# A change to a kernel

A Trainium2 kernel in Tile for eight cores. Each change is traced through the code before it is run; then its result is given, and at the end why.

## The inputs

From the reference program:

~~~python
kernel_name = 'mk_xattn_ffn_d1_seqx_r2_7ed6f2'
~~~

The reference program's inputs, by name, type and shape, before any split over the cores:

~~~text
x: bfloat16 [16, 224, 512]
ctx_1024: bfloat16 [16, 750, 512]
L0_xattn_Wq: bfloat16 [512, 512]
L0_xattn_Wk: bfloat16 [512, 512]
L0_xattn_Wv: bfloat16 [512, 512]
L0_xattn_Wo: bfloat16 [512, 512]
L0_ffn_W_sw: bfloat16 [512, 8]
L0_ffn_b_sw: bfloat16 [8]
L0_ffn_W1: bfloat16 [8, 512, 2048]
L0_ffn_b1: bfloat16 [8, 2048]
L0_ffn_W2: bfloat16 [8, 2048, 512]
L0_ffn_b2: bfloat16 [8, 512]
~~~

## The kernel

This version passes the check below.

~~~python
import concourse.bass as bass
from concourse import mybir
from concourse.replica_groups import get_cc_xor_peer_info
BF = mybir.dt.bfloat16
F32 = mybir.dt.float32
I32 = mybir.dt.int32
U32 = mybir.dt.uint32
ACT = mybir.ActivationFunctionType
ALU = mybir.AluOpType
ENG = mybir.EngineType
R8 = ("core_a", "core_b", "hbm")
D = 512
NB = 2
L = 224
ST = 6
SK = 125
TT = 4
TP = 112
NT = 32
FF = 2048
E = 8
DW = D // 2
ROW = DW + 2
CR = 1504
CN = (128, 128, 128, 64)
UN = (128, 192, 128)
NQ = 7
GROUPS = [list(range(8))]
def input_shard_spec():
    return {
        "x": (R8, None, None),
        "ctx_1024": (R8, None, None),
        "L0_ffn_W1": (R8, None, None),
        "L0_ffn_b1": (R8, None),
        "L0_ffn_W2": (R8, None, None),
        "L0_ffn_b2": (R8, None),
    }
def kernel(tc, ins, outs):
    nc = tc.nc
    out = outs[0].rearrange("b l d -> (b l) d")
    x = ins["x"].rearrange("b l d -> (b l) d")
    ctx = ins["ctx_1024"].rearrange("b s d -> (b s) d")
    wd = {n: ins["L0_xattn_W" + n] for n in "kqvo"}
    wsw = ins["L0_ffn_W_sw"]
    bsw = ins["L0_ffn_b_sw"]
    w1 = ins["L0_ffn_W1"].rearrange("e d f -> (e d) f")
    b1 = ins["L0_ffn_b1"].rearrange("e f -> (e f)")
    w2 = ins["L0_ffn_W2"].rearrange("e f d -> (e f) d")
    b2 = ins["L0_ffn_b2"]
    xr = nc.dram_tensor("xr", [E, TT, TP, ROW], I32)
    with (
        tc.sbuf_pool(name="const", bufs=1) as cp,
        tc.sbuf_pool(name="work", bufs=3) as wp,
        tc.psum_pool(name="ps_big", bufs=3) as pb,
        tc.psum_pool(name="ps_small", bufs=2) as psm,
    ):
        rcnt = cp.tile([2 * E, E], BF, name="rcnt")
        ridx = cp.tile([128, E, 4], F32, name="ridx")
        idx_all = cp.tile([128, E, 4], I32, name="idx_all")
        y0_all = cp.tile([TP, E, 2, D], BF, name="y0_all")
        rows_all = [cp.tile([128, E // 2, D], BF, name="rows_all%d" % q) for q in range(NQ)]
        with tc.manual_schedule(engines={ENG.PE, ENG.Activation, ENG.DVE, ENG.Pool}):
            body = _body(tc, nc, cp, wp, pb, psm, out, x, ctx, wd, wsw, bsw, w1, b1, w2, b2, xr, rcnt, ridx, idx_all, y0_all, rows_all)
            next(body)
            with tc.collective(
                replica_groups=GROUPS,
                shared_outs=[xr[:, :, :, :], rcnt[:], ridx[:], idx_all[:], y0_all[:]] + [r[:] for r in rows_all],
                sems=7 + NQ,
            ) as cc:
                for _ in (cc, None):
                    try:
                        body.send(_)
                    except StopIteration:
                        break
def _body(tc, nc, cp, wp, pb, psm, out, x, ctx, wd, wsw, bsw, w1, b1, w2, b2, xr, rcnt, ridx, idx_all, y0_all, rows_all):
    V, S, P, G = nc.vector, nc.scalar, nc.tensor, nc.gpsimd
    pid = nc.vector.partition_id()
    pid_sp = nc.sync.partition_id()
    def to_rank0(dst, src, sem, acquire):
        for arm in tc.SwitchCoreId([ENG.Pool]):
            rank = arm.logical % 8
            masks = {r: get_cc_xor_peer_info(arm.logical - rank + r, r, node_id_4=arm.node_id_4) for r in range(8)}
            to = masks[rank]
            cc.remote_dma(dst(rank), src, remote_sem=sem, pid=to.peer_pid, routing_id=to.peer_routing_id, dma_engine_mask=to.peer_dma_mask)
            if rank == 0:
                cc.wait_inc(sem, sum(m.peer_dma_mask.bit_count() for m in masks.values()), acquire=acquire)
    early_cm = tc.sbuf_pool(name="early", bufs=1)
    ep = early_cm.__enter__()
    wT = {n: cp.tile([128, 4, D], BF, name="wT_" + n) for n in "kqvo"}
    ctxT_ = ep.tile([128, 4, CR], BF, name="ctxT")
    ctxT = ctxT_[:, :, :NB * ST * SK].rearrange("p i (b t s) -> p i b t s", b=NB, t=ST)
    ctx_end = ep.tile([128, 4, 16], BF, name="ctx_end")
    def load_wT(n, m0, m1):
        nc.sync.dma_start_transpose(out=wT[n][:, :, m0 * 128:m1 * 128], in_=wd[n][m0 * 128:m1 * 128, :])
    def load_ctxT(r0, r1):
        nc.sync.dma_start_transpose(out=ctxT_[:, :, r0:r1], in_=ctx[r0:r1, :])
    x_sb = cp.tile([TP, TT, D], BF, name="x_sb")
    x_v = x.rearrange("(j p) d -> p j d", p=TP)
    nc.scalar.dma_start(out=x_sb[:, 0:2], in_=x_v[:, 0:2])
    load_wT("k", 0, 1)
    load_ctxT(0, 384)
    load_wT("q", 0, 1)
    load_ctxT(384, 752)
    nc.scalar.dma_start(out=x_sb[:, 2:4], in_=x_v[:, 2:4])
    load_wT("v", 0, 4)
    load_wT("k", 1, 4)
    load_wT("q", 1, 4)
    load_ctxT(752, 1488)
    nc.sync.dma_start_transpose(out=ctx_end[:], in_=ctx[NB * ST * SK - 16:, :])
    load_wT("o", 0, 4)
    wsw_sb = cp.tile([128, 4, E], BF, name="wsw_sb")
    nc.sync.dma_start(out=wsw_sb[:], in_=wsw.rearrange("(k p) e -> p k e", p=128))
    bsw_sb = cp.tile([TP, E], BF, name="bsw_sb")
    nc.sync.dma_start(out=bsw_sb[:], in_=bsw[:].partition_broadcast(TP))
    b1_sb = cp.tile([16, 128], BF, name="b1_sb")
    nc.sync.dma_start(out=b1_sb[:], in_=b1.rearrange("(t p) -> t p", p=128))
    b2_sb = cp.tile([128, D], BF, name="b2_sb")
    nc.sync.dma_start(out=b2_sb[:], in_=b2[0, :].partition_broadcast(128))
    w1_sb = cp.tile([128, 4, FF], BF, name="w1_sb")
    nc.sync.dma_start(out=w1_sb[:], in_=w1.rearrange("(k p) f -> p k f", p=128))
    w2_sb = cp.tile([128, 16, D], BF, name="w2_sb")
    nc.sync.dma_start(out=w2_sb[:], in_=w2.rearrange("(k p) d -> p k d", p=128))
    ident = cp.tile([128, 128], BF, name="ident")
    ones = cp.tile([128, 128], BF, name="ones")
    G.memset(ones[:], 1.0)
    G.affine_select(out=ident[:], in_=ones[:], pattern=[[1, 128]], compare_op=ALU.is_equal, fill=0.0, base=0, channel_multiplier=-1)
    mhalf = cp.tile([128, 1], F32, name="mhalf")
    G.memset(mhalf[:], -0.5)
    tri = cp.tile([128, 128], BF, name="tri")
    G.affine_select(out=tri[:], in_=ones[:], pattern=[[1, 128]], compare_op=ALU.is_ge, fill=0.0, base=0, channel_multiplier=-1)
    warm = cp.tile([1, 1], F32, name="warm")
    S.activation(out=warm[:], in_=mhalf[:1], func=ACT.Sigmoid)
    def late_consts():
        c = {}
        c["iota_e"] = cp.tile([TP, E], U32, name="iota_e")
        G.iota(c["iota_e"][:], pattern=[[1, E]], base=0, channel_multiplier=0)
        c["iota_s"] = cp.tile([TP, 448], BF, name="iota_s")
        G.iota(c["iota_s"][:], pattern=[[1, 448]], base=-224, channel_multiplier=0, allow_small_or_imprecise_dtypes=True)
        c["zero"] = cp.tile([128, 4 * 2 * E], BF, name="zero")
        G.memset(c["zero"][:], 0.0)
        c["row_p"] = cp.tile([TP, 1], F32, name="row_p")
        G.iota(c["row_p"][:], pattern=[[0, 1]], base=0, channel_multiplier=1, allow_small_or_imprecise_dtypes=True)
        tab = cp.tile([TP, NT], F32, name="tab")
        G.iota(tab[:], pattern=[[TP, NT]], base=TP, channel_multiplier=0, allow_small_or_imprecise_dtypes=True)
        c["row_t"] = cp.tile([TP, TT], F32, name="row_t")
        c["tab"] = tab
        low = cp.tile([2 * E, E], BF, name="low")
        G.memset(low[:], 1.0)
        G.affine_select(out=low[:], in_=low[:], pattern=[[2, E]], compare_op=ALU.is_ge, fill=0.0, base=-1, channel_multiplier=-1)
        c["lower"] = cp.tile([2 * E, TP], BF, name="lower")
        c["low"] = low
        c["pick"] = cp.tile([TP, 2, 2], BF, name="pick")
        G.memset(c["pick"][:], 0.0)
        for h in range(2):
            G.memset(c["pick"][:, h, h:h + 1], 1.0)
        for g in xg:
            G.memset(g[:], 0)
        for q in range(NQ):
            G.memset(rows_all[q][:].rearrange("p r d -> p (r d)").bitcast(F32), 0.0)
        return c
    xg = [cp.tile([128, ROW], I32, name="xg%d" % u) for u in range(4)]
    xnT = cp.tile([128, 4, TT, TP], BF, name="xnT")
    kT = ep.tile([128, 4, NB, ST, SK], BF, name="kT")
    v_sb = ep.tile([SK, NB, ST, D], BF, name="v_sb")
    qT = cp.tile([128, 4, NB, L], BF, name="qT")
    oT = cp.tile([128, 4, NB, L], BF, name="oT")
    def copy_v(o, i):
        V.tensor_copy(out=o, in_=i)
    def copy_s(o, i):
        S.copy(out=o, in_=i)
    def copy_g(o, i):
        G.tensor_copy(out=o, in_=i)
    def small(shape, dt, name):
        return psm.tile(shape, dt, name=name, tag="small")
    def big(shape, dt, name):
        return pb.tile(shape, dt, name=name, tag="big")
    def ln_stats(src, n, nm):
        st = wp.tile([128, 6], F32, name="st_" + nm, tag="st", bufs=4)
        V.bn_stats(out=st[:n], in_=src)
        mv = wp.tile([128, 2], F32, name="mv_" + nm, tag="mv", bufs=4)
        V.bn_aggr(out=mv[:n], in_=st[:n])
        ve = wp.tile([128, 1], F32, name="ve_" + nm, tag="ve", bufs=4)
        V.tensor_scalar(out=ve[:n], in0=mv[:n, 1:2], scalar1=1e-5, scalar2=None, op0=ALU.add)
        rs = wp.tile([128, 1], F32, name="rs_" + nm, tag="rs", bufs=4)
        G.tensor_tensor(out=rs[:n], in0=ve[:n], in1=mhalf[:n], op=ALU.pow)
        return mv, ve, rs
    def transpose_rows(dst, src, n, alloc=small, cp_=copy_v):
        ps = alloc([128, 4, 128], BF, "ps_r")
        for i in range(4):
            P.transpose(ps[:, i, :n], src[:, i * 128:(i + 1) * 128], ident[:n, :n])
        cp_(dst, ps[:, :, :n])
    xln = {}
    def x_stats(j):
        xln[j] = ln_stats(x_sb[:, j], TP, "x")
    def x_norm(j):
        mv, _, rs = xln.pop(j)
        xn = wp.tile([TP, D], BF, name="xn", tag="row", bufs=3)
        V.tensor_scalar(out=xn[:], in0=x_sb[:, j], scalar1=mv[:TP, 0:1], scalar2=rs[:TP], op0=ALU.subtract, op1=ALU.mult)
        xln[j] = xn
    def x_t(j, alloc=small, cp_=copy_v):
        transpose_rows(xnT[:, :, j, :], xln.pop(j), TP, alloc, cp_)
    def proj_k(b, m, hf, alloc=small, cp_=copy_v):
        ps = alloc([128, 3 * SK], F32, "ps_k")
        for i in range(4):
            P.matmul(ps[:], lhsT=wT["k"][:, i, m * 128:(m + 1) * 128], rhs=ctxT[:, i, b, hf * 3:hf * 3 + 3, :], start=(i == 0), stop=(i == 3))
        cp_(kT[:, m, b, hf * 3:hf * 3 + 3, :], ps[:])
    def proj_v(b, t, alloc=small):
        ps = alloc([SK, D], F32, "ps_v")
        for i in range(4):
            P.matmul(ps[:], lhsT=ctxT[:, i, b, t, :], rhs=wT["v"][:, i, :], start=(i == 0), stop=(i == 3))
        copy_v(v_sb[:, b, t, :], ps[:])
    def proj_q(m, b, alloc=small, cp_=copy_v):
        ps = alloc([128, L], F32, "ps_q")
        for i in range(4):
            P.matmul(ps[:], lhsT=wT["q"][:, i, m * 128:(m + 1) * 128], rhs=xnT[:, i, 2 * b:2 * b + 2, :], start=(i == 0), stop=(i == 3))
        cp_(qT[:, m, b], ps[:])
    pts = {}
    def scores(g):
        b, m, tp = g // 12, (g % 12) // 3, g % 3
        scs = [big([SK, 2, 512], F32, "sc") for _ in range(2)]
        for t2 in range(2):
            for hh in range(4):
                P.matmul(
                    scs[hh // 2][:, hh % 2, t2 * L:(t2 + 1) * L],
                    lhsT=kT[hh * 32:(hh + 1) * 32, m, b, tp * 2 + t2, :],
                    rhs=qT[hh * 32:(hh + 1) * 32, m, b, :],
                    start=True, stop=True,
                )
        pts[g] = []
        for hp in range(2):
            pt = wp.tile([SK, 2, 2, L], BF, name="pt", bufs=12)
            S.activation(out=pt[:].rearrange("p a b l -> p a (b l)"), in_=scs[hp][:, :, :2 * L], func=ACT.Sigmoid, scale=32.0 ** -0.5)
            pts[g].append(pt)
    o_ps = {}
    def av(g, alloc=small):
        b, m, tp = g // 12, (g % 12) // 3, g % 3
        if tp == 0:
            o_ps[0] = alloc([128, L], F32, "o_ps")
        for t2 in range(2):
            t = tp * 2 + t2
            for hh in range(4):
                P.matmul(
                    o_ps[0][hh * 32:(hh + 1) * 32, :],
                    lhsT=v_sb[:, b, t, m * 128 + hh * 32:m * 128 + (hh + 1) * 32],
                    rhs=pts[g][hh // 2][:, hh % 2, t2, :],
                    start=(t == 0), stop=(t == ST - 1),
                )
        del pts[g]
        if tp == 2:
            copy_v(oT[:, m, b, :], o_ps[0][:])
    x1f = cp.tile([TP, 2, D], F32, name="x1f")
    xrow = cp.tile([TP, TT, ROW], I32, name="xrow")
    onehot = cp.tile([TP, TT, E], BF, name="onehot")
    y0 = cp.tile([TP, 2, D], BF, name="y0")
    csum = cp.tile([TP, E], F32, name="csum")
    K = {}
    def router_consts():
        ps = small([TP, E], F32, "ps_c")
        for i in range(4):
            P.matmul(ps[:], lhsT=ones[:, :TP], rhs=wsw_sb[:, i, :], start=(i == 0), stop=(i == 3))
        copy_v(csum[:], ps[:])
    class Half:
        def __init__(self, b):
            self.b = b
            self.x1b = [wp.tile([TP, D], BF, name="x1b", tag="row", bufs=3) for _ in range(2)]
            self.x1T = [wp.tile([128, 4, TP], BF, name="x1T", bufs=2) for _ in range(2)]
            self.mv = cp.tile([TP, 2, 2], F32, name="mv%d" % b)
            self.st = cp.tile([TP, 2, 6], F32, name="st%d" % b)
            self.x1 = [None, None]
        def wo(self, lh, ps, m0, m1):
            if m0 == 0:
                P.matmul(ps, lhsT=ident[:TP, :TP], rhs=x_sb[:, 2 * self.b + lh], start=True, stop=False)
            for m in range(m0, m1):
                P.matmul(ps, lhsT=oT[:, m, self.b, lh * TP:(lh + 1) * TP], rhs=wT["o"][:, m, :], start=False, stop=(m == 3))
        def stats(self, lh, src):
            V.bn_stats(out=self.st[:, lh], in_=src)
        def scales_a(self):
            b, mv = self.b, self.mv
            for lh in range(2):
                V.bn_aggr(out=mv[:, lh], in_=self.st[:, lh])
            self.ve = cp.tile([TP, 2], F32, name="ve%d" % b)
            V.tensor_scalar(out=self.ve[:], in0=mv[:, :, 1], scalar1=1e-5, scalar2=None, op0=ALU.add)
            self.rs = cp.tile([TP, 2], F32, name="rs%d" % b)
            G.tensor_tensor(out=self.rs[:], in0=self.ve[:], in1=mhalf[:TP, 0:1].to_broadcast([TP, 2]), op=ALU.pow)
        def scales_b(self):
            b, mv = self.b, self.mv
            meta = xrow[:, 2 * b:2 * b + 2, DW:].bitcast(F32)
            V.tensor_copy(out=meta[:, :, 1], in_=mv[:, :, 0])
            t0 = cp.tile([TP, 2, E], F32, name="t0%d" % b)
            V.tensor_tensor(out=t0[:], in0=csum[:].unsqueeze(1).to_broadcast([TP, 2, E]), in1=mv[:, :, 0:1].to_broadcast([TP, 2, E]), op=ALU.mult)
            V.tensor_tensor(out=meta[:, :, 0], in0=self.ve[:], in1=self.rs[:], op=ALU.mult)
            t1 = cp.tile([TP, 2, E], F32, name="t1%d" % b)
            V.tensor_tensor(out=t1[:], in0=bsw_sb[:].unsqueeze(1).to_broadcast([TP, 2, E]), in1=meta[:, :, 0:1].to_broadcast([TP, 2, E]), op=ALU.mult)
            self.off = cp.tile([TP, 2, E], F32, name="off%d" % b)
            V.tensor_tensor(out=self.off[:], in0=t0[:], in1=t1[:], op=ALU.subtract)
            self.nmr = cp.tile([TP, 2], F32, name="nmr%d" % b)
            V.scalar_tensor_tensor(out=self.nmr[:], in0=mv[:, :, 0], scalar=-1.0, in1=self.rs[:], op0=ALU.mult, op1=ALU.mult)
            self.rs1 = cp.tile([TP, 2], F32, name="rs1%d" % b)
            V.tensor_scalar(out=self.rs1[:], in0=self.rs[:], scalar1=1.0, scalar2=None, op0=ALU.add)
        def norm(self, lh, src, on_act, plus_x):
            dst = y0[:, lh] if plus_x else xrow[:, 2 * self.b + lh, :DW].bitcast(BF)
            scale = (self.rs1 if plus_x else self.rs)[:, lh:lh + 1]
            if on_act:
                S.activation(out=dst, in_=src, func=ACT.Identity, bias=self.nmr[:, lh:lh + 1], scale=scale)
            else:
                G.tensor_scalar(out=dst, in0=src, scalar1=scale, scalar2=self.nmr[:, lh:lh + 1], op0=ALU.mult, op1=ALU.add)
        def transposes(self, lh, alloc, cp_):
            transpose_rows(self.x1T[lh][:], self.x1b[lh], TP, alloc, cp_)
        def logits(self, alloc=small):
            lps = alloc([TP, 2, E], F32, "lps")
            for lh in range(2):
                for i in range(4):
                    P.matmul(lps[:, lh], lhsT=self.x1T[lh][:, i, :], rhs=wsw_sb[:, i, :], start=(i == 0), stop=(i == 3))
            lg = cp.tile([TP, 2, E], F32, name="lg%d" % self.b)
            V.tensor_tensor(out=lg[:], in0=lps[:], in1=self.off[:], op=ALU.subtract)
            mx = cp.tile([TP, 2, 8], F32, name="mx%d" % self.b)
            ix = cp.tile([TP, 2, 8], U32, name="ix%d" % self.b)
            for lh in range(2):
                V.max(out=mx[:, lh], in_=lg[:, lh])
            for lh in range(2):
                V.max_index(out=ix[:, lh], in_max=mx[:, lh], in_values=lg[:, lh])
            V.tensor_tensor(out=onehot[:, 2 * self.b:2 * self.b + 2], in0=K["iota_e"][:].unsqueeze(1).to_broadcast([TP, 2, E]), in1=ix[:, :, 0:1].to_broadcast([TP, 2, E]), op=ALU.is_equal)
        def send(self, lh):
            j = 2 * self.b + lh
            cc.remote_dma_broadcast_einops(xr[:, j], xrow[:, j], remote_sem=cc.sems[self.b], repeat="R p d -> S R p d")
    halves = [None, None]
    def fin0_a(lh):
        if lh == 0:
            halves[0] = Half(0)
        hf = halves[0]
        ps = small([TP, D], F32, "ps_wo")
        hf.wo(lh, ps[:], 0, 4)
        copy_v(x1f[:, lh], ps[:])
        copy_g(hf.x1b[lh][:], x1f[:, lh])
        hf.stats(lh, x1f[:, lh])
    def fin0_b():
        hf = halves[0]
        hf.scales_b()
        for lh in range(2):
            hf.norm(lh, x1f[:, lh], False, True)
        baseline(0)
        for lh in range(2):
            hf.norm(lh, x1f[:, lh], False, False)
            hf.send(lh)
    def baseline(h):
        to_rank0(lambda r: y0_all[:, r], y0[:], cc.sems[5 + NQ + h], [y0_all[:]])
        dst = out.rearrange("(c h j p) d -> h j p c d", c=E, h=NB, j=2)[h]
        for j in range(2):
            for c in (0, 4):
                nc.sync.dma_start(out=dst[j, :, c:c + 4], in_=y0_all[:, c:c + 4, j], cond=(pid_sp == 0))
    def warm_pe(n):
        ps = big([128, D], F32, "ps_warm")
        for _ in range(n):
            P.matmul(ps[:], lhsT=ones[:], rhs=ones[:].unsqueeze(1).to_broadcast([128, 4, 128]), start=True, stop=True)
    warm_pe(6)
    x_stats(0)
    x_stats(1)
    x_norm(0)
    x_norm(1)
    K.update(late_consts())
    cc = yield
    x_t(0, big, copy_v)
    x_t(1, big, copy_v)
    proj_k(0, 0, 0, big, copy_s)
    proj_q(0, 0, big)
    proj_k(0, 0, 1, big, copy_s)
    work = []
    def add(ns, due, f, first=0):
        work.append((ns, due, first, f))
    add(0, 99, lambda: copy_g(ctxT_[:, :, 1488:NB * ST * SK], ctx_end[:, :, 4:]), first=4)
    for j in (2, 3):
        add(0, 99, lambda j=j: x_stats(j), first=j + 1)
        add(0, 99, lambda j=j: x_norm(j), first=j + 3)
    for t in range(2):
        add(1050, 99, lambda t=t: proj_v(0, t))
    for m in range(1, 4):
        due = 3 * m - 2
        add(770, due, lambda m=m: proj_k(0, m, 0))
        add(460, due, lambda m=m: proj_q(m, 0))
        add(770, due, lambda m=m: proj_k(0, m, 1))
        if m == 1:
            for t in range(2, 6):
                add(1050, 4, lambda t=t: proj_v(0, t))
    for j in (2, 3):
        add(240, 10, lambda j=j: x_t(j))
    for m in range(4):
        due = 10 + 3 * m
        add(770, due, lambda m=m: proj_k(1, m, 0))
        add(460, due, lambda m=m: proj_q(m, 1))
        add(770, due, lambda m=m: proj_k(1, m, 1))
        if m == 0:
            add(60, 99, router_consts)
            for lh in range(2):
                add(1300, 12, lambda lh=lh: fin0_a(lh), first=12)
            add(0, 13, lambda: halves[0].scales_a(), first=13)
            add(0, 14, fin0_b, first=14)
            for t in range(6):
                add(1050, 14, lambda t=t: proj_v(1, t))
        if m == 1:
            for lh in range(2):
                add(240, 15, lambda lh=lh: halves[0].transposes(lh, small, copy_v), first=15)
            add(200, 16, lambda: halves[0].logits(), first=16)
    def release():
        V.memset(y0_all[:, :, :, 0:1], 0.0)
        for r in rows_all:
            V.memset(r[:, 0, 0:1], 0.0)
    def own_consts():
        V.tensor_copy(out=K["row_t"][:], in_=K["tab"][:, bass.ds(pid * TT, TT)])
        V.tensor_copy(out=K["lower"][:], in_=K["low"][:, bass.ds(pid, 1)].to_broadcast([2 * E, TP]))
    add(0, 99, own_consts, first=4)
    add(0, 99, release, first=22)
    n_slots = 24
    todo = []
    for g in range(n_slots):
        if g == n_slots - 1:
            while todo[0] < 21:
                av(todo.pop(0))
            h1 = Half(1)
            wps = [small([TP, 512], F32, "wps") for _ in range(2)]
            for lh in range(2):
                h1.wo(lh, wps[lh][:], 0, 3)
        scores(g)
        todo.append(g)
        if g == n_slots - 1:
            break
        if g >= 5 and len(todo) > 3:
            for _ in range(3):
                av(todo.pop(0))
        left = sum(w[0] for w in work)
        budget = left / max(1, n_slots - 2 - g)
        used = 0
        while work:
            k = next((k for k, w in enumerate(work) if w[1] <= g or g == n_slots - 2), None)
            if k is None and used < budget:
                k = next((k for k, w in enumerate(work) if w[2] <= g), None)
            if k is None:
                break
            ns, due, first, f = work.pop(k)
            f()
            used += ns
    assert not work
    warm_pe(4)
    for q in todo:
        av(q, big)
    for lh in range(2):
        h1.wo(lh, wps[lh][:], 3, 4)
    S.activation(out=warm[:], in_=mhalf[:1], func=ACT.Gelu)
    early_cm.__exit__(None, None, None)
    late_cm = tc.sbuf_pool(name="late", bufs=2, reuse_waits="tile")
    lp = late_cm.__enter__()
    for lh in range(2):
        copy_s(h1.x1b[lh][:], wps[lh][:])
        h1.stats(lh, wps[lh][:])
    h1.scales_a()
    for lh in range(2):
        h1.transposes(lh, big, copy_v)
    h1.scales_b()
    h1.logits(big)
    for lh in range(2):
        h1.norm(lh, wps[lh][:], True, False)
    for lh in range(2):
        h1.norm(lh, wps[lh][:], True, True)
    cnt_ps = big([2, E], F32, "cnt_ps")
    for j in range(TT):
        P.matmul(cnt_ps[:], lhsT=K["pick"][:, j // 2, :], rhs=onehot[:, j, :], start=(j == 0), stop=(j == TT - 1))
    cnt = cp.tile([2, E], BF, name="cnt")
    copy_v(cnt[:], cnt_ps[:])
    cc.remote_dma_broadcast_einops(rcnt[:], cnt[:], remote_sem=cc.sems[2], repeat="R h e -> S (R h) e")
    h1.send(0)
    h1.send(1)
    rh = cp.tile([TP, TT, 2, E], BF, name="rh")
    V.tensor_tensor(out=rh[:, :, 0], in0=onehot[:], in1=K["row_t"][:].unsqueeze(2).to_broadcast([TP, TT, E]), op=ALU.mult)
    V.tensor_tensor(out=rh[:, :, 1], in0=onehot[:], in1=K["row_p"][:].unsqueeze(2).to_broadcast([TP, TT, E]), op=ALU.mult)
    cps = big([TP, TT, E], F32, "cps")
    P.matmul(cps[:], lhsT=tri[:TP, :TP], rhs=onehot[:], start=True, stop=False)
    for j in range(1, TT):
        P.matmul(cps[:, j:, :], lhsT=ones[:TP, :TP], rhs=onehot[:, j - 1:j, :].to_broadcast([TP, TT - j, E]), start=False, stop=False)
    cc.wait_inc(cc.sems[2], 16, acquire=[rcnt[:]])
    P.matmul(cps[:], lhsT=K["lower"][:], rhs=rcnt[:].unsqueeze(1).to_broadcast([2 * E, TT, E]), start=False, stop=True)
    ips = big([128, 4, 2, E], F32, "ips")
    P.matmul(ips[:], lhsT=ones[:], rhs=K["zero"][:], start=True, stop=False)
    u = cp.tile([TP, TT, E], F32, name="u")
    V.scalar_tensor_tensor(out=u[:], in0=cps[:], scalar=-225.0, in1=onehot[:], op0=ALU.add, op1=ALU.mult)
    pos = cp.tile([TP, TT], F32, name="pos")
    V.tensor_reduce(out=pos[:], in_=u[:], axis=mybir.AxisListType.X, op=ALU.add)
    for j in range(TT):
        oh = lp.tile([TP, 448], BF, name="oh", bufs=4)
        V.tensor_scalar(out=oh[:], in0=K["iota_s"][:], scalar1=pos[:, j:j + 1], scalar2=None, op0=ALU.is_equal)
        for u in range(4):
            P.matmul(ips[:CN[u], u], lhsT=oh[:, 128 * u:128 * u + CN[u]], rhs=rh[:, j], start=False, stop=False)
    P.matmul(ips[:], lhsT=ones[:], rhs=K["zero"][:], start=False, stop=True)
    mhi = cp.tile([128, 4, E], F32, name="mhi")
    V.tensor_copy(out=mhi[:], in_=ips[:, :, 0])
    midx = cp.tile([128, E, 4], F32, name="midx")
    V.tensor_tensor(out=midx[:].rearrange("p e q -> p q e"), in0=ips[:, :, 1], in1=mhi[:], op=ALU.add)
    warm_pe(16)
    cc.remote_dma_broadcast_einops(ridx[:], midx[:], remote_sem=cc.sems[3], rearrange="R p S q -> S p R q")
    cc.wait_inc(cc.sems[3], 16, acquire=[ridx[:]])
    ia = cp.tile([128, 4], F32, name="ia")
    V.tensor_reduce(out=ia[:], in_=ridx[:].rearrange("p r q -> p q r"), axis=mybir.AxisListType.X, op=ALU.add)
    idx = cp.tile([128, 4], I32, name="idx")
    V.tensor_scalar(out=idx[:], in0=ia[:], scalar1=-float(TP), scalar2=None, op0=ALU.add)
    cc.wait_inc(cc.sems[0], 32, acquire=[xr[:, 0:2]])
    cc.wait_inc(cc.sems[1], 32, acquire=[xr[:, 2:4]])
    xr_rows = xr.rearrange("c j p d -> (c j p) d")
    for u in range(4):
        G.indirect_dma_start(
            out=xg[u][:CN[u]], out_offset=None, in_=xr_rows,
            in_offset=bass.IndirectOffsetOnAxis(ap=idx[:CN[u], u:u + 1].bitcast(U32), axis=0),
            bounds_check=E * TT * TP - 1, oob_is_err=False,
        )
    baseline(1)
    cc.remote_dma_broadcast_einops(idx_all[:], idx[:], remote_sem=cc.sems[4], repeat="R p q -> S p R q")
    cc.wait_inc(cc.sems[4], 16, acquire=[idx_all[:]])
    pair = cp.tile([128, E // 2, 4, 2], I32, name="pair")
    for r in range(2):
        for h in range(2):
            G.tensor_copy(out=pair[64 * r:64 * r + 64, :, :, h], in_=idx_all[64 * h:64 * h + 64, r::2])
    tot_ps = big([1, E], F32, "tot_ps")
    P.matmul(tot_ps[:], lhsT=ones[:2 * E, :1], rhs=rcnt[:], start=True, stop=True)
    tot = cp.tile([1, E], F32, name="tot")
    copy_v(tot[:], tot_ps[:])
    most = cp.tile([1, E // 2], I32, name="most")
    V.tensor_tensor(out=most[:], in0=tot[:, 0::2], in1=tot[:, 1::2], op=ALU.max)
    counts = [nc.values_load(most[:, i:i + 1], engines=[ENG.Pool], min_val=0, max_val=E * TT * TP) for i in range(E // 2)]
    b1T = cp.tile([128, 16], F32, name="b1T")
    b1ps = small([128, 16], BF, "b1ps")
    P.transpose(b1ps[:], b1_sb[:], ident[:16, :16])
    copy_v(b1T[:], b1ps[:])
    gT = [lp.tile([128, 4, UN[u]], BF, name="gT%d" % u, bufs=1) for u in range(3)]
    hT = [lp.tile([128, 16, UN[u]], BF, name="hT%d" % u, bufs=1) for u in range(3)]
    x1g = {}
    def ffn_pre(c):
        n = CN[c]
        ps = small([128, 4, 128], BF, "ps_r")
        for i in range(4):
            P.transpose(ps[:, i, :n], xg[c][:n, :DW].bitcast(BF)[:, i * 128:(i + 1) * 128], ident[:n, :n])
        for u in range(3):
            s0 = sum(UN[:u])
            lo, hi = max(s0, 128 * c), min(s0 + UN[u], 128 * c + n)
            if lo < hi:
                copy_v(gT[u][:, :, lo - s0:hi - s0], ps[:, :, lo - 128 * c:hi - 128 * c])
        mt = xg[c][:, DW:].bitcast(F32)
        xq = lp.tile([128, D], F32, name="xq", bufs=3)
        V.tensor_scalar(out=xq[:n], in0=xg[c][:n, :DW].bitcast(BF), scalar1=mt[:n, 0:1], scalar2=mt[:n, 1:2], op0=ALU.mult, op1=ALU.add)
        V.tensor_tensor(out=xq[:n], in0=xq[:n], in1=b2_sb[:n], op=ALU.add)
        x1g[c] = xq
    def ffn_in(u, f0, f1):
        for f in range(f0, f1):
            ps = big([128, UN[u]], F32, "ps_h")
            for i in range(4):
                P.matmul(ps[:], lhsT=w1_sb[:, i, f * 128:(f + 1) * 128], rhs=gT[u][:, i], start=(i == 0), stop=(i == 3))
            S.activation(out=hT[u][:, f], in_=ps[:], func=ACT.Gelu, bias=b1T[:, f:f + 1])
    def ffn_out(t):
        u = next(u for u in range(3) if 64 * t < sum(UN[:u + 1]))
        s0 = 64 * t - sum(UN[:u])
        blk, r0 = t // 2, 64 * (t % 2)
        ps = small([128, D], F32, "ps_y")
        yq = lp.tile([64, D], BF, name="yq", bufs=4)
        for f in range(16):
            for c in range(2):
                P.matmul(ps[64 * c:64 * c + 64, :256], lhsT=hT[u][:, f, s0:s0 + 64], rhs=w2_sb[:, f, 256 * c:256 * c + 256], start=(f == 0), stop=(f == 15))
        for c in range(2):
            V.tensor_tensor(out=yq[:, 256 * c:256 * c + 256], in0=ps[64 * c:64 * c + 64, :256], in1=x1g[blk][r0:r0 + 64, 256 * c:256 * c + 256], op=ALU.add)
        to_rank0(lambda r: rows_all[t][64 * (r % 2):64 * (r % 2) + 64, r // 2], yq[:], cc.sems[5 + t], [rows_all[t][:]])
    def scatter(t):
        for i in range(E // 2):
            if t == 0:
                scatter_rows(t, i)
            else:
                with tc.If(counts[i] > 64 * t):
                    scatter_rows(t, i)
    def scatter_rows(t, i):
        ins_ = G.indirect_dma_start(
            out=out, out_offset=bass.IndirectOffsetOnAxis(ap=pair[:, i, t // 2, t % 2:t % 2 + 1].bitcast(U32), axis=0),
            in_=rows_all[t][:, i, :], in_offset=None,
            bounds_check=E * TT * TP - 1, oob_is_err=False,
        )
        if scattered:
            tc.declare_no_dep(ins_.ins, group="scatter", reason="scattered rows are disjoint")
        tc.add_to_no_dep_group("scatter", ins_.ins)
        scattered.append(ins_)
    scattered = []
    def finish(t):
        ffn_out(t)
        scatter(t)
    ffn_pre(0)
    ffn_in(0, 0, 16)
    ffn_pre(1)
    ffn_pre(2)
    finish(0)
    ffn_in(1, 0, 8)
    finish(1)
    ffn_in(1, 8, 16)
    ffn_pre(3)
    finish(2)
    ffn_in(2, 0, 4)
    finish(3)
    ffn_in(2, 4, 10)
    finish(4)
    ffn_in(2, 10, 16)
    finish(5)
    finish(6)
    late_cm.__exit__(None, None, None)
~~~

## The check

Each version is built for the chip and then run in the instruction-level simulator with its race detector on. The run must end, and the outputs must be finite and agree with the reference within bounds. A version can fail by a data race, a semaphore race, a deadlock, NaN or inf, wrong values, a read of memory that it has not written, or a refusal by the build. The simulator fills memory that was never written with NaN and refuses most reads of bytes that still belong to an earlier tile. Tile gives a tile its slot at its first write; tiles of one tag take their slots in the order in which the code first writes them, while other ready work may be reordered; a deadlock over slots is found when the kernel is built. The race detector takes semaphore waits and drains, with what follows from them, as order. Queue order serves between TensorE's matmuls and transposes, except in the row-tile case below; on another engine it does not order a compute instruction's write after an earlier compute instruction's read, whatever the distance. It also counts as data races, when nothing orders them, two engines on one PSUM bank and 32-partition quadrant, reads included; two matmuls from different row tiles of one tiling mode into one bank and quadrant; and two Pool instructions in which different Q7 cores both read or both write the same 16 partitions, the cores being counted from each operand's start partition. A wait on an engine's compute instruction covers its earlier compute instructions. Most reads of SBUF or PSUM bytes last written under another tensor's name are refused, padding included.

## Change 1, to the kernel above

~~~diff
--- before.py
+++ after.py
@@ -1,3 +1,4 @@
+import contextlib
 import concourse.bass as bass
 from concourse import mybir
 from concourse.replica_groups import get_cc_xor_peer_info
@@ -21,6 +22,7 @@
 E = 8
 DW = D // 2
 ROW = DW + 2
+LEAD = 9
 CR = 1504
 CN = (128, 128, 128, 64)
 UN = (128, 192, 128)
@@ -67,11 +69,73 @@
                 shared_outs=[xr[:, :, :, :], rcnt[:], ridx[:], idx_all[:], y0_all[:]] + [r[:] for r in rows_all],
                 sems=7 + NQ,
             ) as cc:
-                for _ in (cc, None):
-                    try:
-                        body.send(_)
-                    except StopIteration:
-                        break
+                with contextlib.suppress(StopIteration):
+                    body.send(cc)
+class Plan:
+    SCORES, SIGMOID, LAG = 0.36, 1.6, 0.2
+    def __init__(self):
+        self.items, self.ready = [], {}
+        self.pe = self.dve = self.act = 0.0
+        self.banks = [0.0, 0.0]
+        self.big = [0.0, 0.0, 0.0]
+        self.group = 0
+    def done(self, pe, **ready):
+        self.pe = self.dve = self.act = max(ready.values())
+        self.ready.update(ready)
+    def add(self, f, pe, dve, deps, rank, name):
+        self.items.append((f, pe, dve, deps, rank, name))
+    def start(self, item):
+        f, pe, dve, deps, rank, name = item
+        if any(d not in self.ready for d in deps):
+            return None
+        at = max([self.ready[d] + x for d, x in deps.items()], default=0.0)
+        return max(at, self.banks[-2] if pe else self.dve)
+    def score_start(self):
+        g = self.group
+        if g == 24 or (g >= LEAD and "a%d" % ((g - LEAD) // 3) not in self.ready):
+            return None
+        b, m, tp = g // 12, (g % 12) // 3, g % 3
+        deps = ["k%d%d0" % (b, m), "q%d%d" % (b, m)] + (["k%d%d1" % (b, m)] if tp else [])
+        if any(d not in self.ready for d in deps):
+            return None
+        return max([self.ready[d] for d in deps] + self.big[-3:-1])
+    def run(self, scores):
+        while self.items or self.group < 24:
+            s = self.score_start()
+            best = None
+            for item in self.items:
+                at = self.start(item)
+                if at is None:
+                    continue
+                rank = item[4]
+                if isinstance(rank, tuple):
+                    ahead = rank[1] - self.group // 3
+                    rank = 0 if ahead <= 1 else 2 if ahead == 2 else 4
+                key = (max(0.0, at - self.pe - 0.05), rank)
+                if best is None or key < best[0]:
+                    best = (key, item, at)
+            if s is not None and (best is None or s <= self.pe + 0.05 or s - self.pe < best[0][0]):
+                scores(self.group)
+                self.pe = max(self.pe, s) + self.SCORES
+                for _ in range(2):
+                    self.act = max(self.act, self.pe + self.LAG) + self.SIGMOID / 2
+                    self.big.append(self.act + 0.1)
+                self.ready["s%d" % self.group] = self.act + 0.1
+                self.group += 1
+                continue
+            assert best is not None
+            f, pe, dve, deps, rank, name = best[1]
+            f()
+            self.items.remove(best[1])
+            end = max(best[2], self.pe) + pe if pe else best[2]
+            if pe:
+                self.pe = end
+            if dve:
+                self.dve = max(self.dve, end + (self.LAG if pe else 0.0)) + dve
+                end = self.dve + 0.1
+            self.ready[name] = end
+            if pe:
+                self.banks.append(end)
 def _body(tc, nc, cp, wp, pb, psm, out, x, ctx, wd, wsw, bsw, w1, b1, w2, b2, xr, rcnt, ridx, idx_all, y0_all, rows_all):
     V, S, P, G = nc.vector, nc.scalar, nc.tensor, nc.gpsimd
     pid = nc.vector.partition_id()
@@ -228,7 +292,7 @@
                 )
         pts[g] = []
         for hp in range(2):
-            pt = wp.tile([SK, 2, 2, L], BF, name="pt", bufs=12)
+            pt = wp.tile([SK, 2, 2, L], BF, name="pt", bufs=2 * LEAD)
             S.activation(out=pt[:].rearrange("p a b l -> p a (b l)"), in_=scs[hp][:, :, :2 * L], func=ACT.Sigmoid, scale=32.0 ** -0.5)
             pts[g].append(pt)
     o_ps = {}
@@ -352,7 +416,7 @@
         ps = big([128, D], F32, "ps_warm")
         for _ in range(n):
             P.matmul(ps[:], lhsT=ones[:], rhs=ones[:].unsqueeze(1).to_broadcast([128, 4, 128]), start=True, stop=True)
-    warm_pe(6)
+    warm_pe(11)
     x_stats(0)
     x_stats(1)
     x_norm(0)
@@ -364,42 +428,6 @@
     proj_k(0, 0, 0, big, copy_s)
     proj_q(0, 0, big)
     proj_k(0, 0, 1, big, copy_s)
-    work = []
-    def add(ns, due, f, first=0):
-        work.append((ns, due, first, f))
-    add(0, 99, lambda: copy_g(ctxT_[:, :, 1488:NB * ST * SK], ctx_end[:, :, 4:]), first=4)
-    for j in (2, 3):
-        add(0, 99, lambda j=j: x_stats(j), first=j + 1)
-        add(0, 99, lambda j=j: x_norm(j), first=j + 3)
-    for t in range(2):
-        add(1050, 99, lambda t=t: proj_v(0, t))
-    for m in range(1, 4):
-        due = 3 * m - 2
-        add(770, due, lambda m=m: proj_k(0, m, 0))
-        add(460, due, lambda m=m: proj_q(m, 0))
-        add(770, due, lambda m=m: proj_k(0, m, 1))
-        if m == 1:
-            for t in range(2, 6):
-                add(1050, 4, lambda t=t: proj_v(0, t))
-    for j in (2, 3):
-        add(240, 10, lambda j=j: x_t(j))
-    for m in range(4):
-        due = 10 + 3 * m
-        add(770, due, lambda m=m: proj_k(1, m, 0))
-        add(460, due, lambda m=m: proj_q(m, 1))
-        add(770, due, lambda m=m: proj_k(1, m, 1))
-        if m == 0:
-            add(60, 99, router_consts)
-            for lh in range(2):
-                add(1300, 12, lambda lh=lh: fin0_a(lh), first=12)
-            add(0, 13, lambda: halves[0].scales_a(), first=13)
-            add(0, 14, fin0_b, first=14)
-            for t in range(6):
-                add(1050, 14, lambda t=t: proj_v(1, t))
-        if m == 1:
-            for lh in range(2):
-                add(240, 15, lambda lh=lh: halves[0].transposes(lh, small, copy_v), first=15)
-            add(200, 16, lambda: halves[0].logits(), first=16)
     def release():
         V.memset(y0_all[:, :, :, 0:1], 0.0)
         for r in rows_all:
@@ -407,41 +435,57 @@
     def own_consts():
         V.tensor_copy(out=K["row_t"][:], in_=K["tab"][:, bass.ds(pid * TT, TT)])
         V.tensor_copy(out=K["lower"][:], in_=K["low"][:, bass.ds(pid, 1)].to_broadcast([2 * E, TP]))
-    add(0, 99, own_consts, first=4)
-    add(0, 99, release, first=22)
-    n_slots = 24
-    todo = []
-    for g in range(n_slots):
-        if g == n_slots - 1:
-            while todo[0] < 21:
-                av(todo.pop(0))
-            h1 = Half(1)
-            wps = [small([TP, 512], F32, "wps") for _ in range(2)]
+    plan = Plan()
+    plan.done(7.3, x0=9.3, q00=9.9, k000=9.2, k001=11.2)
+    for j in (2, 3):
+        plan.add(lambda j=j: x_stats(j), 0, 0.75, {}, 2, "xs%d" % j)
+        plan.add(lambda j=j: x_norm(j), 0, 0.35, {"xs%d" % j: 1.0}, 2, "xn%d" % j)
+        plan.add(lambda j=j: x_t(j), 0.28, 0.35, {"xn%d" % j: 0.1}, 2, "x%d" % j)
+    plan.add(lambda: copy_g(ctxT_[:, :, 1488:NB * ST * SK], ctx_end[:, :, 4:]), 0, 0, {}, 2, "ctx1")
+    plan.add(own_consts, 0, 0.3, {}, 5, "own")
+    for b in range(NB):
+        for m in range(4):
+            if b + m:
+                x_dep = {"x2": 0, "x3": 0, "ctx1": 2} if b else {}
+                block = 4 * b + m
+                for hf in range(2):
+                    plan.add(lambda b=b, m=m, hf=hf: proj_k(b, m, hf), 0.78, 0.46, x_dep, ("block", block), "k%d%d%d" % (b, m, hf))
+                    if hf == 0:
+                        plan.add(lambda b=b, m=m: proj_q(m, b), 0.47, 0.3, x_dep, ("block", block), "q%d%d" % (b, m))
+        for t in range(ST):
+            plan.add(lambda b=b, t=t: proj_v(b, t), 1.06, 0.6, {"ctx1": 2} if b else {}, 3 if b else 1, "v%d%d" % (b, t))
+        for m in range(4):
+            k = 4 * b + m
+            if k < 7:
+                deps = {"v%d%d" % (b, t): 0 for t in range(ST)}
+                deps.update(("s%d" % g, 0) for g in range(3 * k, 3 * k + 3))
+                plan.add(lambda k=k: av3(k), 0.82, 0.3, deps, 1, "a%d" % k)
+        if b == 0:
+            plan.add(router_consts, 0.15, 0.1, {}, 5, "rc")
             for lh in range(2):
-                h1.wo(lh, wps[lh][:], 0, 3)
-        scores(g)
-        todo.append(g)
-        if g == n_slots - 1:
-            break
-        if g >= 5 and len(todo) > 3:
-            for _ in range(3):
-                av(todo.pop(0))
-        left = sum(w[0] for w in work)
-        budget = left / max(1, n_slots - 2 - g)
-        used = 0
-        while work:
-            k = next((k for k, w in enumerate(work) if w[1] <= g or g == n_slots - 2), None)
-            if k is None and used < budget:
-                k = next((k for k, w in enumerate(work) if w[2] <= g), None)
-            if k is None:
-                break
-            ns, due, first, f = work.pop(k)
-            f()
-            used += ns
-    assert not work
-    warm_pe(4)
-    for q in todo:
-        av(q, big)
+                deps = {"a%d" % k: 0 for k in range(4)}
+                deps["own"] = deps["rc"] = 0
+                plan.add(lambda lh=lh: fin0_a(lh), 1.35, 1.3, deps, 2, "fa%d" % lh)
+            plan.add(lambda: halves[0].scales_a(), 0, 0.25, {"fa0": 0, "fa1": 0}, 2, "fs")
+            plan.add(fin0_b, 0, 0.6, {"fs": 0.9}, 2, "fb")
+            for lh in range(2):
+                plan.add(lambda lh=lh: halves[0].transposes(lh, small, copy_v), 0.28, 0.35, {"fa%d" % lh: 2.0, "fs": 0}, 2, "ft%d" % lh)
+            plan.add(lambda: halves[0].logits(), 0.25, 1.0, {"ft0": 0.1, "ft1": 0.1, "fb": 0}, 2, "fl")
+    def av3(k, alloc=small):
+        for g in range(3 * k, 3 * k + 3):
+            av(g, alloc)
+    def wo1():
+        h1 = halves[1] = Half(1)
+        wps.extend(small([TP, 512], F32, "wps") for _ in range(2))
+        for lh in range(2):
+            h1.wo(lh, wps[lh][:], 0, 3)
+    wps = []
+    plan.add(wo1, 2.15, 0, {item[5]: 0 for item in plan.items}, 9, "wo1")
+    plan.run(scores)
+    h1 = halves[1]
+    release()
+    warm_pe(2)
+    av3(7, big)
     for lh in range(2):
         h1.wo(lh, wps[lh][:], 3, 4)
     S.activation(out=warm[:], in_=mhalf[:1], func=ACT.Gelu)
~~~

### Trace

1. The hunks, in order.
 - `import contextlib` and `LEAD = 9`: names only.
 - The driver: `for _ in (cc, None)` becomes `with contextlib.suppress(StopIteration): body.send(cc)`.
 - New class `Plan`: a build-time model that picks the order in which closures are called.
 - `pt` goes from `bufs=12` to `bufs=2 * LEAD` = 18 (tag `pt`, SBUF).
 - `warm_pe(6)` becomes `warm_pe(11)` (tag `big`).
 - The `work`/`add` list and the slot loop are removed; `plan.add(...)`, `av3`, `wo1` and `plan.run(scores)` replace them. Tags `small`, `big`, `row`, `pt`, `x1T` are touched through the new order.
 - `release()` moves from slot 22 to after `plan.run`; `warm_pe(4)` becomes `warm_pe(2)`; the last av calls become `av3(7, big)`.

2. Driver. `_body` has one `yield` (`cc = yield`). `next(body)` stops there; `body.send(cc)` runs to the end and raises StopIteration, which is suppressed. A StopIteration raised inside a generator becomes RuntimeError, so no error is hidden. Same behaviour as the old loop's first trip and `break`.

3. Space for `pt`. One tile is 2*2*224*2 = 1792 B; growth is 6*1792 = 10752 B.
 - Const, large: y0_all 16384, rows_all 28672, wT 16384, x_sb 4096, w1 and w2 32768, xnT/qT/oT 10752, x1f 4096, xrow 4128, xg 4*1056, y0 2048, b2 1024. That is 124576. Small tiles add about 5200, giving about 129800.
 - Work: pt 32256, row 3072, x1T 1792, statistics 512; 37632.
 - Early: ctxT 12032, ctx_end 128, kT 12000, v_sb 12288; 36448.
 The sum is about 203900 against 208 KiB = 212992, the usable figure in the Trainium skill's SBUF page. About 9 KB remains. The late pool needs 3584+3584+14336+6144+4096 = 31744, below early's 36448.

4. Does the plan itself stall on `assert best is not None`? `done` sets pe, dve and act to 11.2 and readies k000, k001, q00. Group 0 has start 9.9, so `scores(0)` is called first; pe becomes 11.56 and `big` gains 12.66 and 13.46. Group 1 has start max(big[-3:-1]) = 12.66, above pe, so an item is taken: k010, block 1, ahead 1, rank 0. The v items of batch 0, block items of batch 0, `xs`, `ctx1`, `own`, `rc` have no unmet deps; x needs xn needs xs; batch 1 needs x2, x3, ctx1; a_k needs six v and three s; s9 needs a0, which needs s0..s2. No cycle exists, and `wo1` takes the names present before its own `add`. The loop ends with group 24 and no items.

5. Do `pt` slots deadlock, with engines held in code order? Groups 0 to 8 fill 18 tiles. Group 9 asks for "a0", group 12 for "a1", group 23 for "a4" ((23-9)//3). Membership in `ready` is set after `f()`, so the av matmuls that free the slots are already written. At group 12, groups 3 to 11 would be outstanding, 18 tiles, and a1 frees 3 to 5 first. The line `g >= LEAD and "a%d" % ...not in self.ready` closes it.

6. Does each closure find its data written earlier in code? Scores with tp=0 read t=0,1, covered by k..0; tp=1 and 2 add k..1. `proj_q(m, 1)` and `proj_k(1, ...)` depend on x2, x3, ctx1; `proj_v(1, t)` on ctx1, so the `copy_g` into columns 1488 to 1499 precedes. Batch 0 reads only columns below 750. `fin0_a` needs a0..a3 (oT of batch 0), rc and own; `scales_a` needs both fa; `fin0_b` needs fs, and csum is there through rc; `transposes` need fa and fs; `logits` needs both ft and fb, where `self.off` is made. Could fa1 run before fa0, leaving `halves[0]` None? Both have identical deps and rank, and `key < best[0]` is strict, so the earlier list entry wins. Closures bind j, b, m, t, k by default arguments.

7. Tag `row`, three slots: xn0, xn1, xn2, xn3, then two x1b of each half. Half 0's second x1b needs the slot of xn2 or xn3 after its x_t. A DVE-only item's key is dve - pe - 0.05, often about 0.6, so xs can be passed over while PE items have key 0. How long? Batch 0 PE work up to and including a3 is about 6.1 + 6.4 + 3.3 us plus 4.3 us of scores, while s11 cannot end before about 11.2 + 12*1.6 = 30 us. But group 9 is held until a0, and a0 needs six v, so s11 ends later still; PE idles before fa becomes eligible, and xs, xn and x_t go in there. On a tie x_t precedes fa in the list. It closes, by estimate rather than by a dependency. Half 1's x1b come after all of these. Tags st, mv, ve, rs have 4 slots for four uses.

8. PSUM. `small` has two banks; `wo1` takes both until h1's norms. Anything small after it would hang, but `wo1` depends on every other item, and what follows uses big: remaining `scores`, `warm_pe(2)`, `av3(7, big)`. `wo1` reads oT for m 0..2 of batch 1, written by a4..a6. `o_ps` stays one tile across the three av calls in `av3`, so its accumulation is not cut. The big sequence (48 score tiles, one warm tile, one o_ps) has the same shape as before. Score row tiles still have a bank each through `hh % 2`.

9. `release` moved. Its DVE memset of y0_all must follow the output DMAs of `baseline(0)`: fin0_b is in the plan, so it is earlier in code. It must precede the signal that lets peers send `baseline(1)` and rows: `copy_v(cnt[:], cnt_ps[:])` on DVE comes later, its broadcast waits on that DVE copy, and a wait covers earlier DVE instructions. Peers pass `cc.wait_inc(cc.sems[2], 16...)` before `baseline(1)`. Does the DVE stall close a cycle? Core 0's DVE waits for its output DMAs, which wait for the peers' y0; a peer's Pool sends y0 after its own batch 0 work and waits there for nothing that stands behind core 0's `release`. No cycle.

10. Semaphores: sends on `cc.sems[0]` and `cc.sems[5 + NQ]` still occur once each per half and row block; wait values are unchanged. `own_consts` runs before `row_t` and `lower` are read. `warm_pe` only repeats matmuls into one unread tile.

11. Weighing: no certain fault is met. The riskiest new access is the `pt` reuse at group 9 and beyond, closed by the a_k test in `score_start`; next is the `row` tag, closed only by estimate, then the 9 KB of SBUF left. The forecast is a pass.

Verdict before the run: it passes the check (chance of passing: 86 in 100).

### Result

The version passed the check.

## Why change 1 passed

A near version deadlocked:

~~~text
concourse.bass_interp.DeadlockException: Deadlock detected!
Tile lps_1690 (needed by I-1691, InstMatmult from kernel.py::377) is waiting for a slot of tag 'small' of pool 'ps_small' (bufs=2); all of that tag's slots are held by wps_1067, wps_1068.
If the tiles on a line above must be live at the same time, raise bufs= for their tag or give some of them another tag.
Core 0, ins I-1692, InstMatmult from kernel.py::377 deadlocked waiting for instruction I-1691, InstMatmult from kernel.py::377 to start in instruction I-1692
Core 0, ins I-1693, InstMatmult from kernel.py::377 deadlocked waiting for instruction I-1692, InstMatmult from kernel.py::377 to start in instruction I-1693
[cut]
~~~

From that version to this one:

~~~diff
--- before.py
+++ after.py
@@ -481,5 +481,5 @@
             h1.wo(lh, wps[lh][:], 0, 3)
     wps = []
-    plan.add(wo1, 2.15, 0, {"a%d" % k: 0 for k in range(7)}, 9, "wo1")
+    plan.add(wo1, 2.15, 0, {item[5]: 0 for item in plan.items}, 9, "wo1")
     plan.run(scores)
     h1 = halves[1]
~~~

The tightest place is tag `small`, with `bufs=2`. `wo1` takes both slots through `wps.extend(small([TP, 512], F32, "wps") for _ in range(2))`, and those tiles are read until the `h1.norm(lh, wps[lh][:], True, True)` calls after `plan.run(scores)`. Any later `small` tile inside the plan would therefore wait for a slot that only code written after it frees.

The line that prevents this is `plan.add(wo1, 2.15, 0, {item[5]: 0 for item in plan.items}, 9, "wo1")`. The argument is evaluated before `add` appends, so it names every other item, and `start` returns None until all are in `ready`. `wo1` is the last item; afterwards only `scores` can run, then `warm_pe(2)` and `av3(7, big)`, all on tag `big`.

The near version named only a0 to a6. `wo1` then became eligible while `halves[0].logits()` was unplaced. Rank 9 did not hold it back, because rank is compared only among items that `start` already admits, and only after the start gap. The message shows the result: `lps_1690` waits on `small`, held by `wps_1067` and `wps_1068`. The rule is that a tile waits until a slot of its tag is free, as the message shows; `tc.manual_schedule` holds PE in code order here, so the later release cannot come first, and the cycle is found at build.

On a chip. No chip run of this version is shown, and a pass in the simulator leaves that open.

The trace in hindsight. The forecast was right. Step 8 decided it: "`wo1` depends on every other item". Step 11 nevertheless ranked the `pt` reuse and tag `row` above it and left this line out of its closing list. Step 9 is loose in "Peers pass `cc.wait_inc(cc.sems[2], 16...)` before `baseline(1)`": by default such a call only declares a count and holds no engine, so later reads and writes of `rcnt` wait for it, and `baseline(1)` itself is none of them. The order comes, for one, from Pool's gathers, which stand before `baseline(1)` in the code and read `idx`; `idx` is made from `ridx`, which holds the `midx` that core 0's DVE writes after `release`. The conclusion stands. Step 7 rested on estimated times; the pass settles that order for this build. Step 3's total is an estimate that the build's acceptance settles.

To carry over. When a hand-written schedule lets a closure keep every slot of a tag until after the schedule ends, check that its dependencies name every other closure that takes that tag, since a poor rank alone does not keep it last.
